# A change to a kernel

A Trainium2 kernel in raw Bass. Each change is traced through the code before it is run; then its result is given, and at the end why.

## The inputs

From the reference program:

~~~python
kernel_name = 'mk_lm_tower_d1_tok_ids1024_r4_59b096'
~~~

The reference program's inputs, by name, type and shape:

~~~text
x: int32 [16, 256]
L0_tok_W: float32 [256, 50257]
L0_attn_w_qkv: float32 [6, 256, 768]
L0_attn_w_out: float32 [6, 256, 256]
L0_attn_b_out: float32 [6, 256]
L0_attn_gamma: float32 [6, 256]
L0_attn_beta: float32 [6, 256]
L0_ffn_gate_w: float32 [256, 8]
L0_ffn_ew1: float32 [8, 256, 512]
L0_ffn_ew2: float32 [8, 256, 512]
L0_ffn_ew3: float32 [8, 512, 256]
L0_ffn_sw1: float32 [256, 512]
L0_ffn_sw2: float32 [256, 512]
L0_ffn_sw3: float32 [512, 256]
~~~

## The kernel

This version passes the check below. Parts that the changes do not touch are left out, as marked.

~~~python
from contextlib import ExitStack
import numpy as np
import concourse.bass as bass
from concourse import mybir
P = 128
def tower(nc, x_ids, tok_w, w_qkv, w_out, b_out, gamma, beta, gate_w, ew1, ew2, ew3, sw1, sw2, sw3, out):
    f32, f16, i32 = mybir.dt.float32, mybir.dt.float16, mybir.dt.int32
    ALU = mybir.AluOpType
    ACT = mybir.ActivationFunctionType
    AX = mybir.AxisListType
    NB, SEQ = x_ids.shape
    D, VOCAB = tok_w.shape
    DEPTH = w_qkv.shape[0]
    E, _, HID = ew1.shape
    TOK = NB * SEQ
    NT = TOK // P
    TB = SEQ // P
    KH = D // P
    HC = HID // P
    NE = E + 1
    ITEMS = DEPTH * NB
    EPS = 1e-5
    TOPK = 2
    SLOT_TILES = (TOK * TOPK + E * (P - 1)) // P + 1
    RING = 4
    assert SLOT_TILES % 2 == 0 and E * P > E * (P - 1)
    WS = 64.0
    KS = 4096.0
    PS = 256.0
    VCH = 512
    VBUF = 4
    VSTEP = VCH * VBUF
    VBLK = VCH // P
    STRETCH = 7
    VROWS = STRETCH * VSTEP
    NSTRETCH = -(-VOCAB // VROWS)
    def first_column(eng, step, j):
        v, last = step * VSTEP + j * VCH, VOCAB - VCH
        return eng.snap(v - (v > last) * (v - last)).with_bounds(min_val=0, max_val=last, guaranteed_mod_val=0, out_of_modulus=1)
    emb_rows = nc.dram_tensor("emb_rows", (VROWS, D), f32, kind="Internal").ap()
    x_rows = nc.dram_tensor("x_rows", (TOK + P, 2 * D), f16, kind="Internal").ap()
    acc_rows = nc.dram_tensor("acc_rows", (TOK + P, D), f32, kind="Internal").ap()
    slot_rows = nc.dram_tensor("slot_rows", (P * SLOT_TILES, 2), i32, kind="Internal").ap()
    h0_rows = nc.dram_tensor("h0_rows", (TOK, D), f32, kind="Internal").ap()
    def wait(eng, sem, value):
        if not (isinstance(value, int) and value <= 0):
            eng.wait_ge(sem, value)
    ctx = ExitStack()
    with ctx:
        def sb(name, shape, dt, where=ctx):
            return where.enter_context(nc.sbuf_tensor(name, shape, dt))
        def sem(name):
            return ctx.enter_context(nc.semaphore(name))
        X = sb("X", [P, NT, D], f32)
# ... lines 55 to 60 left out
        before = sb("before", [P, P], f16)
# ... lines 62 to 69 left out
        pb = [ctx.enter_context(nc.psum_tensor(f"bank{i}", [P, 512], f32)) for i in range(8)]
# ... lines 71 to 80 left out
        s_h0st = [sem(f"s_h0st{i}") for i in range(4)]
        s_reuse, s_passed = sem("s_reuse"), sem("s_passed")
        s_id, s_idmax, s_wstage, s_gap = sem("s_id"), sem("s_idmax"), sem("s_wstage"), sem("s_gap")
        s_st, s_stat, s_var, s_rstd, s_norm = sem("s_st"), sem("s_stat"), sem("s_var"), sem("s_rstd"), sem("s_norm")
        NG4 = NT // 4
        emb = ExitStack()
        VW = [sb(f"VW{i}", [P, KH, VCH], f32, emb) for i in range(VBUF)]
        VR = [sb(f"VR{i}", [P, VBLK, D], f32, emb) for i in range(VBUF)]
        FST = [sb(f"FST{i}", [P, KH * 2 * HID + HC * D], f32, emb) for i in range(2)]
# ... lines 90 to 94 left out
        WQKV = KH * 3 * D
        WL = WQKV + KH * D
        Wst = sb("Wst", [P, WL], f32, att)
        WSL = NB // 2
        WSN = WL // WSL
        Wsc = sb("Wsc", [P, WSN], f32, att)
        Wn = sb("Wn", [P, 2, WL], f16, att)
        Wc = sb("Wc", [P, 2, WL], f16, att)
        rows = sb("rows", [P, 2, 3, D], f32, att)
# ... lines 104 to 106 left out
        hf = sb("hf", [P, TB, D], f32, att)
        hhl = sb("hhl", [P, 2, TB, D], f16, att)
        hT = sb("hT", [P, 2, KH, SEQ], f16, att)
        EQ = sb("EQ", [P, KH, SEQ], f32, att)
        EQhl = sb("EQhl", [P, 2, KH, SEQ], f16, att)
        eqT = sb("eqT", [P, 2, TB, D], f16, att)
        EK = sb("EK", [P, TB, D], f32, att)
        khl = sb("khl", [P, 2, TB, D], f16, att)
        vT = sb("vT", [P, 2, KH, SEQ], f16, att)
        MT = sb("MT", [P, 2, KH, D], f16, att)
        PR = sb("PR", [P, 2, KH, D], f16, att)
# ... lines 118 to 120 left out
        s_rows = sem("s_rows")
        s_wsc, s_wnhi, s_wnlo = sem("s_wsc"), sem("s_wnhi"), sem("s_wnlo")
        s_wq, s_wk, s_wv, s_wo = sem("s_wq"), sem("s_wk"), sem("s_wv"), sem("s_wo")
        s_astat, s_amv, s_avar, s_arstd, s_xn = (sem(n) for n in ("s_astat", "s_amv", "s_avar", "s_arstd", "s_xn"))
        s_hg, s_hb, s_hhi, s_h, s_xb = (sem(n) for n in ("s_hg", "s_hb", "s_hhi", "s_h", "s_xb"))
        s_th, s_hT = sem("s_th"), sem("s_hT")
        s_q, s_qmax, s_nqmax, s_eq, s_eqhi, s_eqlo, s_tq, s_eqT, s_rzq = (
            sem(n) for n in ("s_q", "s_qmax", "s_nqmax", "s_eq", "s_eqhi", "s_eqlo", "s_tq", "s_eqT", "s_rzq"))
        s_k, s_kmax, s_nkmax, s_ek, s_rzk, s_rzks, s_khi, s_klo = (
            sem(n) for n in ("s_k", "s_kmax", "s_nkmax", "s_ek", "s_rzk", "s_rzks", "s_khi", "s_klo"))
        s_v, s_vhi, s_vlo = sem("s_v"), sem("s_vhi"), sem("s_vlo")
        s_m, s_mhi, s_mlo = sem("s_m"), sem("s_mhi"), sem("s_mlo")
        s_p, s_phi, s_plo = sem("s_p"), sem("s_phi"), sem("s_plo")
        s_o, s_x = sem("s_o"), sem("s_x")
        b_h, b_q, b_k, b_v, b_e, b_m, b_p, b_o = pb
        hT_ps = b_h[:, :].bitcast(f16).rearrange("p (a k n) -> p a k n", a=2, k=KH)
        eqT_ps = b_e[:, :].bitcast(f16).rearrange("p (a k n) -> p a k n", a=2, k=TB)
        q_ps = b_q[:, :].rearrange("p (k n) -> p k n", k=KH)
# ... lines 139 to 201 left out
        def stretches(eng):
            eng.wait_ge(s_idmax, 1)
            return eng.snap(eng.value_load(idmax[0:1, 0:1], min_val=0, max_val=VOCAB - 1) // VROWS + 1)
        def steps(eng):
            return eng.snap(stretches(eng) * STRETCH)
        def layer(u):
            return u // NB
        def seq(u):
            return u % NB
        def tiles(u):
            return X[:, bass.ds(seq(u) * TB, TB), :]
        def wview(w, part, j, k, c0, n):
            at = k * 3 * D + j * D + c0 if j < 3 else WQKV + k * D + c0
            return w[:, part, at:at + n]
        PARTS = [(0, 0), (0, 1), (1, 0)]
        def item_loop(eng, one, lead, prepare=False):
            for t in range(-lead, 1):
                one(t, prepare and t == 0)
            if not prepare:
                with eng.Fori(1, ITEMS - lead) as t:
                    one(t, False)
            else:
                with eng.Fori(1, NB // 2) as t:
                    one(t, True)
                with eng.Fori(NB // 2, NB) as t:
                    one(t, False)
                with eng.Fori(1, DEPTH - 1) as l:
                    with eng.Fori(0, NB // 2) as b:
                        one(eng.snap(l * NB + b), True)
                    with eng.Fori(NB // 2, NB) as b:
                        one(eng.snap(l * NB + b), False)
                with eng.Fori(ITEMS - NB, ITEMS - lead) as t:
                    one(t, False)
            for t in range(ITEMS - lead, ITEMS):
                one(t, False)
        EARLY = 2
        def have(u):
            return not isinstance(u, int) or 0 <= u < ITEMS
        @block.sync
        def _(sp):
# ... lines 242 to 244 left out
            def load_expert(e):
                if e >= 2:
                    sp.wait_ge(s_flo, e - 1)
                w1, w2, w3 = (ew1[e], ew2[e], ew3[e]) if e < E else (sw1, sw2, sw3)
                st = FST[e % 2]
                st12 = st[:, 0:FW12].rearrange("p (k w n) -> p k w n", k=KH, w=2)
                sp.dma_start(st12[:, :, 0, :], w1.rearrange("(k p) n -> p k n", p=P)).then_inc(s_fstage[e % 2], 16)
                sp.dma_start(st12[:, :, 1, :], w2.rearrange("(k p) n -> p k n", p=P)).then_inc(s_fstage[e % 2], 16)
                sp.dma_start(st[:, FW12:].rearrange("p (c n) -> p c n", c=HC),
                             w3.rearrange("(c p) n -> p c n", p=P)).then_inc(s_fstage[e % 2], 16)
# ... lines 255 to 257 left out
            def load(step, v0, j):
                if not isinstance(step, int):
                    sp.wait_ge(s_wtr[j], step)
                sp.dma_start(VW[j][:, :, :], src[:, :, bass.ds(v0, VCH)]).then_inc(s_wload[j], 16)
            for j in range(VBUF):
                load(0, j * VCH, j)
# ... lines 264 to 276 left out
            for l in range(DEPTH):
                if l:
                    sp.wait_ge(s_wsc, WSL * l)
                sp.dma_start(Wst[:, 0:WQKV].rearrange("p (k n) -> p k n", k=KH),
                             w_qkv[l].rearrange("(k p) n -> p k n", p=P)).then_inc(s_wstage, 16)
# ... lines 282 to 285 left out
                for r, v in enumerate((gamma, beta, b_out)):
                    sp.dma_start(rows[:, l % 2, r, :], v[l:l + 1, :].broadcast_to([P, D])).then_inc(s_rows, 16)
                sp.wait_ge(s_wnlo, WSL * (l + 1))
                for j, (used, ready) in enumerate(((s_q, s_wq), (s_k, s_wk), (s_v, s_wv), (s_p, s_wo))):
                    if l:
                        sp.wait_ge(used, NB * l)
# ... lines 292 to 295 left out
                    for a in range(2):
                        sp.dma_start(part(Wc, a), part(Wn, a)).then_inc(ready, 16)
            def load_h0(g):
                if g >= 2:
                    sp.wait_ge(s_h1, g - 1)
                sp.dma_start(h0b[:, g % 2, :, :], h0_rows.rearrange("(t p) d -> p t d", p=P)[:, 4 * g:4 * g + 4, :])\
                  .then_inc(s_h0ld[g % 2], 16)
# ... lines 303 to 315 left out
                             xhl[:, g % 2, :, :, :].rearrange("p t a d -> p t (a d)")).then_inc(s_xst[g % 2], 16)
            sp.wait_ge(s_scat, 16 * TOPK * NT)
            sp.dma_start(slots[:, :, :].rearrange("p t c -> p (t c)"), slot_rows.rearrange("(p t) c -> p (t c)", p=P)).then_inc(s_slots, 16)
            for g in range(NG4):
                sp.wait_ge(s_acc, 4 * (g + 1))
                sp.dma_start(acc_rows[g * 4 * P:(g + 1) * 4 * P, :].rearrange("(t p) d -> p t d", p=P),
                             X[:, 4 * g:4 * g + 4, :]).then_inc(s_accinit, 16)
            sp.wait_ge(s_sadd, 16 * SLOT_TILES)
            flat = out.rearrange("b s d -> (b s) d")
            for g in range(4):
                at = slice(g * TOK // 4, (g + 1) * TOK // 4)
                sp.dma_start(flat[at, :], acc_rows[at, :]).then_inc(s_out, 16)
            sp.wait_ge(s_out, 64)
        @block.gpsimd
        def _(pool):
            pool.memset(ident[:, :], 0.0).then_inc(s_id, 1)
            pool.memset(mhalf[:, :], -0.5)
            pool.wait_ge(s_id, 1)
            pool.affine_select(out=ident[:, :], in_=ident[:, :], compare_op=ALU.not_equal, fill=1.0, base=0,
                               pattern=[[-1, P]], channel_multiplier=1).then_inc(s_id, 1)
            pool.wait_ge(s_id, 2)
            pool.tensor_copy(ident16[:, :], ident[:, :])
            pool.memset(ones16[:, :], 1.0).then_inc(s_id, 1)
            pool.wait_ge(s_id, 3)
            pool.affine_select(out=before[:, :], in_=ones16[:, :], compare_op=ALU.is_gt, fill=0.0, base=0,
                               pattern=[[1, P]], channel_multiplier=-1).then_inc(s_const, 1)
            pool.memset(epst[:, :], EPS)
            pool.wait_ge(s_ids, 16)
            pool.sem_inc(s_reuse, 1)
            with pool.Fori(0, stretches(pool)) as q:
                for j in range(VBUF):
                    pool.wait_ge(s_wst[j], (q + 1) * (STRETCH * 16))
                pool.sem_inc(s_passed, 1)
                for t in range(NT):
                    pool.indirect_dma_start(out=X[:, t, :], out_offset=None, in_=emb_rows,
                                            in_offset=bass.IndirectOffsetOnAxis(ap=idx[:, t:t + 1], axis=0),
                                            bounds_check=VROWS - 1, oob_is_err=False)\
                        .then_inc(s_gath[t // 8], 16)
                for g in range(4):
                    pool.wait_ge(s_gath[g], (q + 1) * 128)
                pool.sem_inc(s_passed, 1)
                pool.tensor_scalar(idx[:, :], idx[:, :], -VROWS, None, ALU.add).then_inc(s_reuse, 1)
                pool.wait_ge(s_reuse, q + 2)
                pool.sem_inc(s_passed, 1)
            for g in range(4):
                pool.wait_ge(s_stat, 8 * (g + 1))
                v = mv[:, 8 * g:8 * g + 8, 1]
                pool.tensor_scalar(v, v, EPS, None, ALU.add).then_inc(s_var, 1)
                pool.wait_ge(s_var, g + 1)
                pool.tensor_tensor(rstd[:, 8 * g:8 * g + 8], v, mhalf[:, 0:8], ALU.pow).then_inc(s_rstd, 1)
            def cut(n):
                lo = bass.ds((n % WSL) * WSN, WSN)
                pool.wait_ge(s_wnhi, n + 1)
                pool.sem_inc(s_passed, 1)
                pool.tensor_tensor(Wn[:, 1, lo], Wsc[:, :], Wn[:, 0, lo], ALU.subtract).then_inc(s_wnlo, 1)
            for n in range(WSL):
                cut(n)
            def one(t, prep):
                u = t + 3
                if have(u):
                    pool.wait_ge(s_amv, u + 1)
                    pool.tensor_tensor(avar[:, :], amv[:, :, 1], epst[:, :], ALU.add).then_inc(s_avar, 1)
                    pool.wait_ge(s_avar, u + 1)
                    wait(pool, s_xn, u)
                    pool.tensor_tensor(arstd[:, :], avar[:, :], mhalf[:, 0:TB], ALU.pow).then_inc(s_arstd, 1)
                    pool.wait_ge(s_rows, 48 * (layer(u) + 1))
                    pool.wait_ge(s_xn, u + 1)
                    pool.sem_inc(s_passed, 1)
                    row = lambda r: rows[:, bass.ds(layer(u) % 2, 1), r, :].broadcast_to([P, TB, D])
                    pool.tensor_tensor(xn[:, :, :], xn[:, :, :], row(0), ALU.mult).then_inc(s_hg, 1)
                    pool.wait_ge(s_hg, u + 1)
                    wait(pool, s_th, u)
                    pool.sem_inc(s_passed, 1)
                    pool.tensor_tensor(hf[:, :, :], xn[:, :, :], row(1), ALU.add)
                    pool.tensor_tensor(hhl[:, 0, :, :], xn[:, :, :], row(1), ALU.add).then_inc(s_hhi, 1)
                    pool.wait_ge(s_hhi, u + 1)
                    pool.tensor_tensor(hhl[:, 1, :, :], hf[:, :, :], hhl[:, 0, :, :], ALU.subtract).then_inc(s_h, 1)
                    pool.tensor_tensor(tiles(u), tiles(u), row(2), ALU.add).then_inc(s_xb, 1)
                if prep:
                    cut(t + WSL if isinstance(t, int) else pool.snap(WSL * (layer(t) + 1) + t % WSL))
            item_loop(pool, one, 3, prepare=True)
            pool.wait_ge(s_x, NB + ITEMS)
            pool.iota(iota8[:, :], pattern=[[1, E]], base=0, channel_multiplier=0)
            pool.iota(iota_t[:, :], pattern=[[1, SLOT_TILES]], base=0, channel_multiplier=0)
            for c in range(TOPK):
                pool.iota(pay[:, c, :, 0], pattern=[[P, NT]], base=0, channel_multiplier=1)
            pool.iota(blank[:, :, 0], pattern=[[0, SLOT_TILES]], base=TOK, channel_multiplier=1)
            pool.memset(blank[:, :, 1], 0)
            pool.memset(zrow[:, :], 0.0).then_inc(s_ffnc, 1)
            def low(g):
                pool.wait_ge(s_fxhi, g + 1)
                pool.tensor_tensor(xhl[:, g % 2, :, 1, :], xf[:, g % 2, :, :], xhl[:, g % 2, :, 0, :], ALU.subtract).then_inc(s_fxlo, 1)
            for g in range(NG4):
                pool.wait_ge(s_stat, NT + 4 * (g + 1))
                v = mv[:, 4 * g:4 * g + 4, 1]
                pool.tensor_scalar(v, v, EPS, None, ALU.add).then_inc(s_var, 1)
                pool.wait_ge(s_var, 4 + g + 1)
                pool.tensor_tensor(rstd[:, 4 * g:4 * g + 4], v, mhalf[:, 0:4], ALU.pow).then_inc(s_rstd, 1)
                if g:
                    low(g - 1)
            low(NG4 - 1)
            pool.wait_ge(s_pay, 1)
            pool.wait_ge(s_blank, 16)
            for c in range(TOPK):
                for t in range(NT):
                    pool.indirect_dma_start(out=slot_rows, out_offset=bass.IndirectOffsetOnAxis(ap=sloti[:, 2, c, t:t + 1], axis=0),
                                            in_=pay[:, c, t, :], in_offset=None).then_inc(s_scat, 16)
            pool.wait_ge(s_slots, 16)
# ... lines 424 to 426 left out
            def gather(j):
                if j >= RING:
                    pool.wait_ge(s_tx, j - RING + 1)
                pool.indirect_dma_start(out=xg[j % RING], out_offset=None, in_=x_rows,
                                        in_offset=bass.IndirectOffsetOnAxis(ap=slots[:, j, 0:1], axis=0)).then_inc(s_xg[j % RING], 16)
            pool.wait_ge(s_texp, 1)
            for j in range(RING - 1):
                gather(j)
            for j in range(SLOT_TILES):
# ... lines 436 to 440 left out
                else:
                    pool.wait_ge(s_sadd, 16 * j)
                pool.indirect_dma_start(out=acc_rows, out_offset=bass.IndirectOffsetOnAxis(ap=slots[:, j, 0:1], axis=0),
                                        in_=yout[:, j % 2, :], in_offset=None, compute_op=ALU.add).then_inc(s_sadd, 16)
        @block.tensor
        def _(pe):
# ... lines 447 to 449 left out
            def chunk(step, j):
                pe.wait_ge(s_wload[j], (step + 1) * 16)
                if not (isinstance(step, int) and step == 0):
                    pe.wait_ge(s_wcp[j], step * 2)
                for v in range(VBLK):
                    for k in range(KH):
                        last = nc.tensor.transpose(pb[2 * j + v // 2][:, (v % 2) * D + k * P:(v % 2) * D + k * P + P],
                                                   VW[j][:, k, v * P:(v + 1) * P], ident[:, :])
                last.then_inc(s_wtr[j], 1)
            for j in range(VBUF):
                chunk(0, j)
            with pe.Fori(1, n) as step:
                for j in range(VBUF):
                    chunk(step, j)
            for j in range(VBUF):
                pe.wait_ge(s_wcp[j], n * 2)
            def product(dst, m, lhs, rhs, sem_):
                for o in range(m):
                    last = None
                    for i, (a, b) in enumerate(PARTS):
                        for k in range(2):
                            last = mm(dst[:, o, :], lhs(a, k, o), rhs(b, k), start=(i == 0 and k == 0), stop=(i == 2 and k == 1))
                last.then_inc(sem_, 1)
            def flip(dst, src, sem_):
                for a in range(2):
                    for k in range(2):
                        for t in range(2):
                            last = nc.tensor.transpose(dst[:, a, k, t * P:(t + 1) * P], src[:, a, t, k * P:(k + 1) * P], ident16[:, :])
                last.then_inc(sem_, 1)
            blk = lambda o: slice(o * P, (o + 1) * P)
            def one(t, prep):
                u = t + 1
                if have(u):
                    pe.wait_ge(s_hT, u + 1)
                    pe.wait_ge(s_wq, 32 * (layer(u) + 1))
                    wait(pe, s_eqhi, u)
                    product(q_ps, KH, lambda a, k, o: wview(Wc, a, 0, k, o * P, P), lambda b, k: hT[:, b, k, :], s_q)
                if have(t):
                    pe.wait_ge(s_eqT, t + 1)
                    pe.wait_ge(s_klo, t + 1)
                    wait(pe, s_mlo, t)
                    product(m_ps, KH, lambda a, k, o: eqT[:, a, k, blk(o)], lambda b, k: khl[:, b, k, :], s_m)
                if have(u):
                    pe.wait_ge(s_wk, 32 * (layer(u) + 1))
                    wait(pe, s_ek, u)
                    product(k_ps, TB, lambda a, k, o: hT[:, a, k, blk(o)], lambda b, k: wview(Wc, b, 1, k, 0, D), s_k)
                if have(t):
                    pe.wait_ge(s_mlo, t + 1)
                    pe.wait_ge(s_wo, 32 * (layer(t) + 1))
                    wait(pe, s_plo, t)
                    product(p_ps, KH, lambda a, k, o: MT[:, a, k, blk(o)], lambda b, k: wview(Wc, b, 3, k, 0, D), s_p)
                if have(u):
                    pe.wait_ge(s_wv, 32 * (layer(u) + 1))
                    wait(pe, s_vlo, u)
                    product(v_ps, KH, lambda a, k, o: wview(Wc, a, 2, k, o * P, P), lambda b, k: hT[:, b, k, :], s_v)
                if have(t + 2):
                    pe.wait_ge(s_h, t + 3)
                    wait(pe, s_hT, t + 2)
                    flip(hT_ps, hhl, s_th)
                if have(u):
                    pe.wait_ge(s_eqlo, u + 1)
                    wait(pe, s_eqT, u)
                    flip(eqT_ps, EQhl, s_tq)
                if have(t):
                    pe.wait_ge(s_plo, t + 1)
                    pe.wait_ge(s_vlo, t + 1)
                    wait(pe, s_x, t + NB)
                    product(o_ps, TB, lambda a, k, o: vT[:, a, k, blk(o)], lambda b, k: PR[:, b, k, :], s_o)
            item_loop(pe, one, 2)
            pe.wait_ge(s_x, NB + ITEMS)
            pe.wait_ge(s_gwlo, 1)
            def turn(g):
                pe.wait_ge(s_fxlo, g + 1)
                if g >= 2:
                    pe.wait_ge(s_xT, 2 * (g - 1))
                for a in range(2):
                    dst = pb[2 * (g % 2) + a][:, :].bitcast(f16).rearrange("p (k n) -> p k n", k=KH)
                    for k in range(KH):
                        for t in range(4):
                            last = nc.tensor.transpose(dst[:, k, t * P:(t + 1) * P], xhl[:, g % 2, t, a, k * P:(k + 1) * P], ident16[:, :])
                last.then_inc(s_fT, 1)
            def route(g):
                pe.wait_ge(s_xT, 2 * (g + 1))
                if g >= 2:
                    pe.wait_ge(s_gcp, g - 1)
                for t in range(4):
                    for i, (a, b) in enumerate(PARTS):
                        for k in range(KH):
                            last = mm(pb[4 + g % 2][:, t * E:(t + 1) * E], xT[:, a, k, (4 * g + t) * P:(4 * g + t + 1) * P],
                                      gwp[:, b, k, :], start=(i == 0 and k == 0), stop=(i == 2 and k == 1))
                last.then_inc(s_gate, 1)
            for g in range(NG4):
                turn(g)
                if g:
                    route(g - 1)
            route(NG4 - 1)
            pe.wait_ge(s_gcp, NG4)
            def ranks():
                pe.wait_ge(s_mask, 1)
                m = mask[:, :, :].rearrange("p t e -> p (t e)")
                mm(pb[6][:, 0:NT * E], before[:, :], m, start=True, stop=True)
                mm(pb[7][:, 0:NT * E], ones16[:, :], m, start=True, stop=True).then_inc(s_rank, 1)
            def cols(w, e, k, c0, n):
                if isinstance(e, int):
                    return w[:, e, k, c0:c0 + n]
                return w[:, :, :, :].rearrange("p e k n -> p (e k n)")[:, bass.ds(e + (k * w.shape[3] + c0), n)]
            def up(i, p, e, src):
                if not (isinstance(i, int) and i < 2):
                    pe.wait_ge(s_g, i - 1)
                for w in range(2):
                    for c in range(HC):
                        n_ = 0
                        for a, b in PARTS:
                            for k in range(KH):
                                last = mm(pb[2 * p + w][:, c * P:(c + 1) * P], cols((W12h, W12l)[a], e, k, w * HID + c * P, P),
                                          src(b, k), start=(n_ == 0), stop=(n_ == 5))
                                n_ += 1
                last.then_inc(s_h12, 1)
            def down(i, p, e):
                pe.wait_ge(s_glo, i + 1)
                if not isinstance(e, int) and not (isinstance(i, int) and i < NT + 2):
                    pe.wait_ge(s_yout, i - NT - 1)
                elif not (isinstance(i, int) and i < 2):
                    pe.wait_ge(s_acc, i - 1)
                n_ = 0
                for a, b in PARTS:
                    for c in range(HC):
                        last = mm(pb[4 + p][:, 0:D], gThl[:, p, a, c, :], cols((W3h, W3l)[b], e, c, 0, D), start=(n_ == 0), stop=(n_ == 11))
                        n_ += 1
                last.then_inc(s_y, 1)
            def up_shared(i, p):
                up(i, p, E, lambda b, k: xT[:, b, k, bass.ds(i * P, P)])
            up_shared(0, 0)
            up_shared(1, 1)
# ... lines 584 to 592 left out
            def which(j):
                e = pe.value_load(texp[0:1, bass.ds(j, 1)], min_val=0, max_val=E - 1)
                return pe.snap(e * (KH * 2 * HID)), pe.snap(e * (HC * D))
            def turn_slots(j, b, nth):
                p = b % 2
                pe.wait_ge(s_xg[b], 16 * nth)
                if not (isinstance(j, int) and j < 2):
                    pe.wait_ge(s_txcp, j - 1)
                dst = pb[6 + p][:, 0:D].bitcast(f16).rearrange("p (a k n) -> p a k n", a=2, k=KH)
                for a in range(2):
                    for k in range(KH):
                        last = nc.tensor.transpose(dst[:, a, k, :], xg[b][:, a * D + k * P:a * D + (k + 1) * P], ident16[:, :])
                last.then_inc(s_tx, 1)
            def up_slots(j, p, e):
                pe.wait_ge(s_txcp, j + 1)
                up(j + NT, p, e, lambda b, k: xTg[:, p, b, k, :])
# ... lines 609 to 634 left out
        def _(act):
            A = nc.scalar.activation
            def expert_high(e):
                act.wait_ge(s_fstage[e % 2], 48 * (e // 2 + 1))
                A(W12h[:, e, :, :].rearrange("p k n -> p (k n)"), FST[e % 2][:, 0:FW12], ACT.Copy, scale=WS)
                A(W3h[:, e, :, :].rearrange("p k n -> p (k n)"), FST[e % 2][:, FW12:], ACT.Copy, scale=WS).then_inc(s_fhi, 1)
# ... lines 641 to 643 left out
            def chunk(step, v0, j):
                act.wait_ge(s_wtr[j], step + 1)
                if not (isinstance(step, int) and step == 0):
                    act.wait_ge(s_wst[j], step * 16)
                A(VR[j][:, 0:2, :].rearrange("p a b -> p (a b)"), pb[2 * j][:, :], ACT.Copy).then_inc(s_wcp[j], 1)
                act.wait_ge(s_wcp[j], (step + 1) * 2)
                act.wait_ge(s_reuse, step // STRETCH + 1)
                act.dma_start(emb_rows[bass.ds(v0, VCH), :].rearrange("(v p) d -> p v d", p=P), VR[j][:, :, :]).then_inc(s_wst[j], 16)
            for j in range(VBUF):
                chunk(0, j * VCH, j)
# ... lines 654 to 657 left out
            for e in range(EARLY, NE):
                expert_high(e)
            def cut(n, l, s):
                at = bass.ds(s * WSN, WSN)
                act.wait_ge(s_wstage, 32 * (l + 1))
                wait(act, s_wnlo, n)
                A(Wsc[:, :], Wst[:, at], ACT.Copy, scale=WS).then_inc(s_wsc, 1)
                act.wait_ge(s_wsc, n + 1)
                if not (isinstance(l, int) and l == 0):
                    act.wait_ge(s_wo, 32 * l)
                A(Wn[:, 0, at], Wsc[:, :], ACT.Copy).then_inc(s_wnhi, 1)
            for n_ in range(WSL):
                cut(n_, 0, n_)
            def one(t, prep):
                u = t + 1
                if have(t):
                    act.wait_ge(s_v, t + 1)
                    wait(act, s_o, t)
                    A(vT[:, 0, :, :], v_ps, ACT.Copy, scale=1.0 / WS).then_inc(s_vhi, 1)
                if have(t):
                    act.wait_ge(s_m, t + 1)
                    act.wait_ge(s_rzq, t + 1)
                    wait(act, s_p, t)
                    for k in range(KH):
                        last = A(MT[:, 0, k, :], m_ps[:, k, :], ACT.Copy, scale=rzq[:, k:k + 1])
                    last.then_inc(s_mhi, 1)
                if have(u):
                    act.wait_ge(s_nqmax, u + 1)
                    wait(act, s_eqlo, u)
                    wait(act, s_rzq, u)
                    for k in range(KH):
                        last = A(EQ[:, k, :], q_ps[:, k, :], ACT.Exp, bias=nqmax[:, k:k + 1], scale=1.0 / WS, accum_out=zq[:, k:k + 1])
                    last.then_inc(s_eq, 1)
                    wait(act, s_tq, u)
                    for k in range(KH):
                        last = A(EQhl[:, 0, k, :], q_ps[:, k, :], ACT.Exp, bias=nqmax[:, k:k + 1], scale=1.0 / WS)
                    last.then_inc(s_eqhi, 1)
                    act.wait_ge(s_nkmax, u + 1)
                    wait(act, s_klo, u)
                    for k in range(TB):
                        last = A(EK[:, k, :], k_ps[:, k, :], ACT.Exp, bias=nkmax[:, k:k + 1], scale=1.0 / WS, accum_out=zk[:, k:k + 1])
                    last.then_inc(s_ek, 1)
                if have(t):
                    act.wait_ge(s_p, t + 1)
                    wait(act, s_o, t)
                    A(PR[:, 0, :, :], p_ps, ACT.Copy, scale=PS / (KS * WS)).then_inc(s_phi, 1)
                if have(u):
                    act.wait_ge(s_rzks, u + 1)
                    wait(act, s_m, u)
                    for k in range(TB):
                        last = A(khl[:, 0, k, :], EK[:, k, :], ACT.Copy, scale=rzks[:, k:k + 1])
                    last.then_inc(s_khi, 1)
                if have(t + 2):
                    act.wait_ge(s_th, t + 3)
                    A(hT[:, :, :, :], hT_ps, ACT.Copy).then_inc(s_hT, 1)
                if have(u):
                    act.wait_ge(s_tq, u + 1)
                    A(eqT[:, :, :, :], eqT_ps, ACT.Copy).then_inc(s_eqT, 1)
                if prep:
                    l = layer(t) + 1
                    cut(t + WSL if isinstance(t, int) else act.snap(WSL * l + t % WSL), l, t % WSL)
            item_loop(act, one, 2, prepare=True)
            act.wait_ge(s_gw, 16)
            A(gwp[:, 0, :, :], gw[:, :, :], ACT.Copy).then_inc(s_gwhi, 1)
            def turned(g):
                act.wait_ge(s_fT, g + 1)
                for a in range(2):
                    A(xT[:, a, :, g * 4 * P:(g + 1) * 4 * P],
                      pb[2 * (g % 2) + a][:, :].bitcast(f16).rearrange("p (k n) -> p k n", k=KH), ACT.Copy).then_inc(s_xT, 1)
            for g in range(NG4):
                act.wait_ge(s_xf, g + 1)
                if g >= 2:
                    act.wait_ge(s_fT, g - 1)
                    act.wait_ge(s_xst[g % 2], 16 * (g // 2))
                A(xhl[:, g % 2, :, 0, :], xf[:, g % 2, :, :], ACT.Copy).then_inc(s_fxhi, 1)
                if g:
                    turned(g - 1)
            turned(NG4 - 1)
            act.wait_ge(s_gap, 1)
            A(gexp[:, :], gap[:, :], ACT.Exp).then_inc(s_gexp, 1)
            for w in range(2):
                act.wait_ge(s_xst[w], 16 * NG4 // 2)
            def gate(i, p, between=None):
                act.wait_ge(s_h12, i + 1)
                if not (isinstance(i, int) and i < 2):
                    act.wait_ge(s_g, i - 1)
                A(silu[:, p, :, :], pb[2 * p][:, :].rearrange("p (c n) -> p c n", c=HC), ACT.Silu, scale=1.0 / WS).then_inc(s_silu, 1)
                if between:
                    between()
                act.wait_ge(s_g, i + 1)
                if not (isinstance(i, int) and i < 2):
                    act.wait_ge(s_y, i - 1)
                A(gThl[:, p, 0, :, :], gT32[:, p, :, :], ACT.Copy).then_inc(s_ghi, 1)
            gate(0, 0)
            gate(1, 1)
            with act.Fori(1, NT // 2) as h:
                i = act.snap(h * 2)
                gate(i, 0)
                gate(act.snap(i + 1), 1)
            def turned_slots(j, p):
                act.wait_ge(s_tx, j + 1)
                A(xTg[:, p, :, :, :], pb[6 + p][:, 0:D].bitcast(f16).rearrange("p (a k n) -> p a k n", a=2, k=KH), ACT.Copy)\
                    .then_inc(s_txcp, 1)
            turned_slots(0, 0)
            with act.Fori(0, SLOT_TILES // 2 - 1) as h:
                j = act.snap(h * 2)
                gate(j + NT, 0, lambda: turned_slots(j + 1, 1))
                gate(j + NT + 1, 1, lambda: turned_slots(j + 2, 0))
            gate(SLOT_TILES - 2 + NT, 0, lambda: turned_slots(SLOT_TILES - 1, 1))
            gate(SLOT_TILES - 1 + NT, 1)
        @block.vector
        def _(dve):
            V = nc.vector
            dve.wait_ge(s_idrow, 16)
            V.tensor_reduce(idmax[:, 0:1], idrow[:, :], AX.X, ALU.max).then_inc(s_idmax, 1)
            dve.wait_ge(s_idmax, 1)
            def expert_low(e):
                dve.wait_ge(s_fstage[e % 2], 48 * (e // 2 + 1))
                dve.wait_ge(s_fhi, e + 1)
                V.scalar_tensor_tensor(W12l[:, e, :, :].rearrange("p k n -> p (k n)"), FST[e % 2][:, 0:FW12], WS,
                                       W12h[:, e, :, :].rearrange("p k n -> p (k n)"), ALU.mult, ALU.subtract)
                V.scalar_tensor_tensor(W3l[:, e, :, :].rearrange("p k n -> p (k n)"), FST[e % 2][:, FW12:], WS,
                                       W3h[:, e, :, :].rearrange("p k n -> p (k n)"), ALU.mult, ALU.subtract).then_inc(s_flo, 1)
            for e in range(EARLY):
                expert_low(e)
            n = steps(dve)
            def chunk(step, j):
                dve.wait_ge(s_wtr[j], step + 1)
                if not (isinstance(step, int) and step == 0):
                    dve.wait_ge(s_wst[j], step * 16)
                V.tensor_copy(VR[j][:, 2:4, :].rearrange("p a b -> p (a b)"), pb[2 * j + 1][:, :]).then_inc(s_wcp[j], 1)
            for j in range(VBUF):
                chunk(0, j)
            with dve.Fori(1, n) as step:
                for j in range(VBUF):
                    chunk(step, j)
            for e in range(EARLY, NE):
                expert_low(e)
            for g in range(4):
                dve.wait_ge(s_gath[g], (n // STRETCH) * 128)
                for t in range(8 * g, 8 * g + 8):
                    V.bn_stats(stats[:, t % 8, :], X[:, t, :]).then_inc(s_st, 1)
                dve.wait_ge(s_st, 8 * (g + 1))
                for t in range(8 * g, 8 * g + 8):
                    V.bn_aggr(mv[:, t, :], stats[:, t % 8:t % 8 + 1, :]).then_inc(s_stat, 1)
                dve.wait_ge(s_h0st[g], 16)
                dve.wait_ge(s_rstd, g + 1)
                for t in range(8 * g, 8 * g + 8):
                    last = V.tensor_scalar(X[:, t, :], X[:, t, :], mv[:, t, 0:1], rstd[:, t:t + 1], ALU.subtract, ALU.mult)
                    if t % TB == TB - 1:
                        last.then_inc(s_x, 1)
            def norm(u):
                dve.wait_ge(s_arstd, u + 1)
                wait(dve, s_hhi, u)
                for k in range(TB):
                    last = V.tensor_scalar(xn[:, k, :], X[:, bass.ds(seq(u) * TB + k, 1), :].rearrange("p a n -> p (a n)"),
                                           amv[:, k, 0:1], arstd[:, k:k + 1], ALU.subtract, ALU.mult)
                last.then_inc(s_xn, 1)
            def add(t):
                dve.wait_ge(s_o, t + 1)
                dve.wait_ge(s_xb, t + 1)
                V.scalar_tensor_tensor(tiles(t), o_ps, 1.0 / PS, tiles(t), ALU.mult, ALU.add).then_inc(s_x, 1)
            def one(t, prep):
                u, w = t + 1, t + 3
                if have(t - 1):
                    add(t - 1)
                if have(t):
                    dve.wait_ge(s_vhi, t + 1)
                    V.scalar_tensor_tensor(vT[:, 1, :, :], v_ps, 1.0 / WS, vT[:, 0, :, :], ALU.mult, ALU.subtract).then_inc(s_vlo, 1)
                if have(u):
                    dve.wait_ge(s_q, u + 1)
                    V.tensor_reduce(qmax[:, :], q_ps, AX.X, ALU.max).then_inc(s_qmax, 1)
                    dve.wait_ge(s_qmax, u + 1)
                    wait(dve, s_eqhi, u)
                    V.tensor_scalar(nqmax[:, :], qmax[:, :], -1.0 / WS, None, ALU.mult).then_inc(s_nqmax, 1)
                if have(w):
                    dve.wait_ge(s_x, w + 1)
                    for k in range(TB):
                        V.bn_stats(stats[:, k, :], X[:, bass.ds(seq(w) * TB + k, 1), :].rearrange("p a n -> p (a n)")).then_inc(s_astat, 1)
                if have(t):
                    dve.wait_ge(s_mhi, t + 1)
                    if have(w):
                        dve.wait_ge(s_astat, (w + 1) * TB)
                        wait(dve, s_avar, w)
                    for k in range(KH):
                        last = V.scalar_tensor_tensor(MT[:, 1, k, :], m_ps[:, k, :], rzq[:, k:k + 1], MT[:, 0, k, :], ALU.mult, ALU.subtract)
                    last.then_inc(s_mlo, 1)
                if have(w):
                    if not have(t):
                        dve.wait_ge(s_astat, (w + 1) * TB)
                        wait(dve, s_avar, w)
                    for k in range(TB):
                        last = V.bn_aggr(amv[:, k, :], stats[:, k:k + 1, :])
                    last.then_inc(s_amv, 1)
                if have(u):
                    dve.wait_ge(s_k, u + 1)
                    V.tensor_reduce(kmax[:, :], k_ps, AX.X, ALU.max).then_inc(s_kmax, 1)
                    dve.wait_ge(s_kmax, u + 1)
                    V.tensor_scalar(nkmax[:, :], kmax[:, :], -1.0 / WS, None, ALU.mult).then_inc(s_nkmax, 1)
                    dve.wait_ge(s_eqhi, u + 1)
                    V.reciprocal(rzq[:, :], zq[:, :]).then_inc(s_rzq, 1)
                    V.tensor_tensor(EQhl[:, 1, :, :], EQ[:, :, :], EQhl[:, 0, :, :], ALU.subtract).then_inc(s_eqlo, 1)
                    dve.wait_ge(s_ek, u + 1)
                    V.reciprocal(rzk[:, :], zk[:, :]).then_inc(s_rzk, 1)
                    dve.wait_ge(s_rzk, u + 1)
                    V.tensor_scalar(rzks[:, :], rzk[:, :], KS, None, ALU.mult).then_inc(s_rzks, 1)
                if have(t):
                    dve.wait_ge(s_phi, t + 1)
                    V.scalar_tensor_tensor(PR[:, 1, :, :], p_ps, PS / (KS * WS), PR[:, 0, :, :], ALU.mult, ALU.subtract).then_inc(s_plo, 1)
                if have(u):
                    dve.wait_ge(s_rzks, u + 1)
                    dve.wait_ge(s_khi, u + 1)
                    for k in range(TB):
                        last = V.scalar_tensor_tensor(khl[:, 1, k, :], EK[:, k, :], rzks[:, k:k + 1], khl[:, 0, k, :], ALU.mult, ALU.subtract)
                    last.then_inc(s_klo, 1)
                if have(w):
                    norm(w)
            item_loop(dve, one, 3)
            add(ITEMS - 1)
            dve.wait_ge(s_x, NB + ITEMS)
            def gates_out(g):
                dve.wait_ge(s_gate, g + 1)
                V.tensor_copy(gates[:, 4 * g:4 * g + 4, :], pb[4 + g % 2][:, 0:4 * E].rearrange("p (t e) -> p t e", t=4)).then_inc(s_gcp, 1)
            dve.wait_ge(s_gwhi, 1)
            V.tensor_tensor(gwp[:, 1, :, :], gw[:, :, :], gwp[:, 0, :, :], ALU.subtract).then_inc(s_gwlo, 1)
            def add_h0(g):
                x4 = X[:, 4 * g:4 * g + 4, :]
                dve.wait_ge(s_h0ld[g % 2], 16 * (g // 2 + 1))
                V.tensor_tensor(x4, x4, h0b[:, g % 2, :, :], ALU.add).then_inc(s_h1, 1)
                dve.wait_ge(s_h1, g + 1)
                half = 4 * (g % 2)
                for t in range(4):
                    V.bn_stats(stats[:, half + t, :], X[:, 4 * g + t, :]).then_inc(s_st, 1)
                dve.wait_ge(s_st, NT + 4 * (g + 1))
                for t in range(4):
                    V.bn_aggr(mv[:, 4 * g + t, :], stats[:, half + t:half + t + 1, :]).then_inc(s_stat, 1)
            add_h0(0)
            for g in range(NG4):
                if g + 1 < NG4:
                    add_h0(g + 1)
                dve.wait_ge(s_rstd, 4 + g + 1)
                if g >= 2:
                    dve.wait_ge(s_fxlo, g - 1)
                for t in range(4):
                    last = V.tensor_scalar(xf[:, g % 2, t, :], X[:, 4 * g + t, :], mv[:, 4 * g + t, 0:1], rstd[:, 4 * g + t:4 * g + t + 1],
                                           ALU.subtract, ALU.mult)
                last.then_inc(s_xf, 1)
                if g >= 2:
                    gates_out(g - 2)
            gates_out(NG4 - 2)
            gates_out(NG4 - 1)
            count = [0]
            def link(ins):
                count[0] += 1
                ins.then_inc(s_route, 1)
                dve.wait_ge(s_route, count[0])
            dve.wait_ge(s_gcp, NG4)
            for w in range(2):
                dve.wait_ge(s_xst[w], 16 * NG4 // 2)
            for t in range(NT):
                last = V.max(top8[:, t, :], gates[:, t, :])
            link(last)
            for t in range(NT):
# ... lines 921 to 924 left out
            link(V.tensor_copy(iota8f[:, :], iota8[:, :]))
            V.tensor_tensor(gap[:, :], top8[:, :, 1], top8[:, :, 0], ALU.subtract).then_inc(s_gap, 1)
            dve.wait_ge(s_gexp, 1)
            link(V.tensor_scalar(gden[:, :], gexp[:, :], 1.0, None, ALU.add))
# ... lines 929 to 936 left out
            def gated(i, p):
                dve.wait_ge(s_silu, i + 1)
                if not (isinstance(i, int) and i < 2):
                    dve.wait_ge(s_ghi, i - 1)
                V.scalar_tensor_tensor(gT32[:, p, :, :], pb[2 * p + 1][:, :].rearrange("p (c n) -> p c n", c=HC), 1.0 / WS,
                                       silu[:, p, :, :], ALU.mult, ALU.mult).then_inc(s_g, 1)
            def glow(i, p):
                dve.wait_ge(s_ghi, i + 1)
                V.tensor_tensor(gThl[:, p, 1, :, :], gT32[:, p, :, :], gThl[:, p, 0, :, :], ALU.subtract).then_inc(s_glo, 1)
            def share(i, p):
                dve.wait_ge(s_y, i + 1)
                x = X[:, bass.ds(i, 1), :].rearrange("p a n -> p (a n)")
                V.scalar_tensor_tensor(x, pb[4 + p][:, 0:D], 1.0 / WS, x, ALU.mult, ALU.add).then_inc(s_acc, 1)
            for i in range(2):
# ... lines 951 to 969 left out
            while step < E:
                V.tensor_copy(ends[:, 1 - at, 0:step], ends[:, at, 0:step])
                link(V.tensor_tensor(ends[:, 1 - at, step:], ends[:, at, step:], ends[:, at, 0:E - step], ALU.add))
                at, step = 1 - at, 2 * step
            link(V.tensor_tensor(ends[:, 2, :], ends[:, at, :], ends[:, 4, :], ALU.subtract))
            link(V.tensor_scalar(ends[:, 3, :], ends[:, 2, :], float(P), None, ALU.mult))
            link(V.tensor_tensor(scan[:, 1 - src, :, :], scan[:, src, :, :], totals[:, :, :], ALU.subtract))
            link(V.tensor_tensor(place[:, :, :], place[:, :, :], scan[:, 1 - src, :, :], ALU.add))
            link(V.tensor_tensor(place[:, :, :], place[:, :, :], ends[:, 3:4, :].broadcast_to(shape), ALU.add))
# ... lines 979 to 1002 left out
            def weigh(j, p):
                dve.wait_ge(s_y, j + NT + 1)
                if not (isinstance(j, int) and j < 2):
                    dve.wait_ge(s_sadd, (j - 1) * 16)
                w = slots[:, bass.ds(j, 1), 1:2].bitcast(f32).rearrange("p a n -> p (a n)")
                V.tensor_scalar(yout[:, p, :], pb[4 + p][:, 0:D], w, None, ALU.mult).then_inc(s_yout, 1)
            def pair(j, first=False):
                gated(j + NT, 0)
                if not first:
                    weigh(j - 1, 1)
                glow(j + NT, 0)
                gated(j + NT + 1, 1)
                weigh(j, 0)
                glow(j + NT + 1, 1)
# ... lines 1017 to 1021 left out
_INS = ["x", "L0_tok_W", "L0_attn_w_qkv", "L0_attn_w_out", "L0_attn_b_out", "L0_attn_gamma", "L0_attn_beta",
        "L0_ffn_gate_w", "L0_ffn_ew1", "L0_ffn_ew2", "L0_ffn_ew3", "L0_ffn_sw1", "L0_ffn_sw2", "L0_ffn_sw3"]
def kernel(**inputs):
# ... lines 1025 to 1028 left out
    for name in _INS:
        a = np.ascontiguousarray(inputs[name])
        arrays[f"in_{name}"] = a
        args.append(nc.dram_tensor(f"in_{name}", a.shape, mybir.dt.from_np(a.dtype), kind="ExternalInput").ap())
    shape = (*inputs["x"].shape, inputs["L0_tok_W"].shape[0])
    args.append(nc.dram_tensor("out_rows", shape, mybir.dt.float32, kind="ExternalOutput").ap())
# ... lines 1035 to 1037 left out
~~~

## The check

Each version is built for the chip and then run in the instruction-level simulator with its race detector on. The run must end, and the outputs must be finite and agree with the reference within bounds. A version can fail by a data race, a semaphore race, a deadlock, NaN or inf, wrong values, a read of memory that it has not written, or a refusal by the build. The simulator fills memory that was never written with NaN and refuses most reads of bytes that still belong to an earlier tile.

## Change 1, to the kernel above

~~~diff
--- before.py
+++ after.py
@@ -357,19 +357,19 @@
                 pool.tensor_scalar(idx[:, :], idx[:, :], -VROWS, None, ALU.add).then_inc(s_reuse, 1)
                 pool.wait_ge(s_reuse, q + 2)
                 pool.sem_inc(s_passed, 1)
+            def cut(n):
+                lo = bass.ds((n % WSL) * WSN, WSN)
+                pool.wait_ge(s_wnhi, n + 1)
+                pool.sem_inc(s_passed, 1)
+                pool.tensor_tensor(Wn[:, 1, lo], Wsc[:, :], Wn[:, 0, lo], ALU.subtract).then_inc(s_wnlo, 1)
             for g in range(4):
                 pool.wait_ge(s_stat, 8 * (g + 1))
                 v = mv[:, 8 * g:8 * g + 8, 1]
                 pool.tensor_scalar(v, v, EPS, None, ALU.add).then_inc(s_var, 1)
                 pool.wait_ge(s_var, g + 1)
                 pool.tensor_tensor(rstd[:, 8 * g:8 * g + 8], v, mhalf[:, 0:8], ALU.pow).then_inc(s_rstd, 1)
-            def cut(n):
-                lo = bass.ds((n % WSL) * WSN, WSN)
-                pool.wait_ge(s_wnhi, n + 1)
-                pool.sem_inc(s_passed, 1)
-                pool.tensor_tensor(Wn[:, 1, lo], Wsc[:, :], Wn[:, 0, lo], ALU.subtract).then_inc(s_wnlo, 1)
-            for n in range(WSL):
-                cut(n)
+                for n in range(WSL * max(g - 1, 0) // 3, WSL * g // 3):
+                    cut(n)
             def one(t, prep):
                 u = t + 3
                 if have(u):
@@ -493,6 +493,10 @@
                     pe.wait_ge(s_wk, 32 * (layer(u) + 1))
                     wait(pe, s_ek, u)
                     product(k_ps, TB, lambda a, k, o: hT[:, a, k, blk(o)], lambda b, k: wview(Wc, b, 1, k, 0, D), s_k)
+                if have(t + 2):
+                    pe.wait_ge(s_h, t + 3)
+                    wait(pe, s_hT, t + 2)
+                    flip(hT_ps, hhl, s_th)
                 if have(t):
                     pe.wait_ge(s_mlo, t + 1)
                     pe.wait_ge(s_wo, 32 * (layer(t) + 1))
@@ -502,10 +506,6 @@
                     pe.wait_ge(s_wv, 32 * (layer(u) + 1))
                     wait(pe, s_vlo, u)
                     product(v_ps, KH, lambda a, k, o: wview(Wc, a, 2, k, o * P, P), lambda b, k: hT[:, b, k, :], s_v)
-                if have(t + 2):
-                    pe.wait_ge(s_h, t + 3)
-                    wait(pe, s_hT, t + 2)
-                    flip(hT_ps, hhl, s_th)
                 if have(u):
                     pe.wait_ge(s_eqlo, u + 1)
                     wait(pe, s_eqT, u)
@@ -709,6 +709,8 @@
                     last.then_inc(s_khi, 1)
                 if have(t + 2):
                     act.wait_ge(s_th, t + 3)
+                    if have(u):
+                        act.wait_ge(s_v, u + 1)
                     A(hT[:, :, :, :], hT_ps, ACT.Copy).then_inc(s_hT, 1)
                 if have(u):
                     act.wait_ge(s_tq, u + 1)
@@ -793,13 +795,19 @@
                     chunk(step, j)
             for e in range(EARLY, NE):
                 expert_low(e)
-            for g in range(4):
+            def first_stats(g):
                 dve.wait_ge(s_gath[g], (n // STRETCH) * 128)
+                if g:
+                    dve.wait_ge(s_stat, 8 * g)
                 for t in range(8 * g, 8 * g + 8):
                     V.bn_stats(stats[:, t % 8, :], X[:, t, :]).then_inc(s_st, 1)
                 dve.wait_ge(s_st, 8 * (g + 1))
                 for t in range(8 * g, 8 * g + 8):
                     V.bn_aggr(mv[:, t, :], stats[:, t % 8:t % 8 + 1, :]).then_inc(s_stat, 1)
+            first_stats(0)
+            for g in range(4):
+                if g < 3:
+                    first_stats(g + 1)
                 dve.wait_ge(s_h0st[g], 16)
                 dve.wait_ge(s_rstd, g + 1)
                 for t in range(8 * g, 8 * g + 8):
@@ -861,6 +869,8 @@
                     V.reciprocal(rzk[:, :], zk[:, :]).then_inc(s_rzk, 1)
                     dve.wait_ge(s_rzk, u + 1)
                     V.tensor_scalar(rzks[:, :], rzk[:, :], KS, None, ALU.mult).then_inc(s_rzks, 1)
+                if have(w):
+                    norm(w)
                 if have(t):
                     dve.wait_ge(s_phi, t + 1)
                     V.scalar_tensor_tensor(PR[:, 1, :, :], p_ps, PS / (KS * WS), PR[:, 0, :, :], ALU.mult, ALU.subtract).then_inc(s_plo, 1)
@@ -870,8 +880,6 @@
                     for k in range(TB):
                         last = V.scalar_tensor_tensor(khl[:, 1, k, :], EK[:, k, :], rzks[:, k:k + 1], khl[:, 0, k, :], ALU.mult, ALU.subtract)
                     last.then_inc(s_klo, 1)
-                if have(w):
-                    norm(w)
             item_loop(dve, one, 3)
             add(ITEMS - 1)
             dve.wait_ge(s_x, NB + ITEMS)
~~~

### Trace

1. Hunks, in order.
   - Pool: `cut` is defined earlier, and its first calls move into the four-group `rstd` loop (mv, rstd, Wsc, Wn, s_wnhi, s_wnlo).
   - PE: `flip(hT_ps, hhl, s_th)` moves ahead of products p and v (bank b_h).
   - ACT: the hT copy gains `act.wait_ge(s_v, u + 1)`.
   - DVE: `first_stats` runs one group ahead, with an added s_stat wait (stats, mv, X).
   - DVE: `norm(w)` moves before the plo and klo work (xn, amv, arstd).

2. Cut ranges. The gates `g < 4` and `8 * g` give NT=32. A group ends with `t % TB`; SEQ=256 gives TB=2, NB=16 and WSL=8, consistent with two b_e halves of one bank. g=0: range(0,0). g=1: range(0,2). g=2: range(2,5). g=3: range(5,8). All eight cuts occur once and in order.

3. Can an early cut deadlock? Pool's cut 0 waits s_wnhi 1. ACT's cut 0 waits s_wstage 32, with no wnlo wait; cut 1 waits wnlo 1, which pool's cut 0 gives. Pool's rstd for g=2 now follows cuts 0 and 1. DVE's norm of g=2 waits s_rstd 3, but ACT's printed cut lines need nothing from it. `first_stats(3)` runs after the norm of g=1, needing s_rstd 2, which pool issues before any cut. So even a demand for s_stat 32 is met. The sync lines before the Wst load are partly left out; no printed line makes them depend on s_rstd or s_x.

4. Do early cuts write bytes still in use from `emb`? Pool writes Wn[:,1] after s_stat 16, and DVE issued every `expert_low` before those statistics. Pool itself has waited s_wst for all VR stores, and ACT's s_wnhi lies behind its `expert_high` calls. The printed readers of FST, VW and VR are finished.

5. Statistics lookahead. stats has eight slots reused per group. `first_stats(1)` waits s_stat 8, so group 0's bn_aggr reads are complete; groups 2 and 3 wait 16 and 24. s_st targets remain 8, 16, 24, 32. Meanwhile pool changes mv tiles 0..7 while DVE writes tiles 8..15, which are disjoint. X of group g is normalized only after s_h0st[g] and s_rstd g+1, and each group's bn_stats wait s_gath[g]. The s_x order is unchanged, and item 0's later reuse of stats is behind s_rstd 4, hence s_stat 32.

6. hT is single-buffered. Does the earlier flip let ACT overwrite it while products read it? PE order is now q(u), m(t), k(u), flip(t+2), p(t), v(u). s_th t+3 no longer covers v(u). ACT's added wait s_v u+1 does, and the Trainium skill's TensorE page says matmuls complete in program order, so q(u) and k(u) are covered too.
   - t=-2: u=-1, no reader, no wait.
   - t=-1: u=0, wait s_v 1 before item 1 is copied.
   - t=5: item 7 waits s_v 7, which is v(6).
   - t=ITEMS-3: u=ITEMS-2, waited.
   - t=ITEMS-2: no flip.

7. hT_ps and hhl. The flip of t+2 keeps `wait(pe, s_hT, t + 2)`, so the earlier copy has left b_h. Pool overwrites hhl for the next item only after s_th. Bank b_h holds only this transpose, so no open accumulation group is disturbed.

8. Cycle through the flip? PE iteration t waits s_h t+3: item t+2, pool one(t-1). That needs DVE norm(t+2) in iteration t-1, behind s_ek t+1, which needs k(t) in PE iteration t-1. Pool's s_th t+2 is the flip in PE iteration t-1. Pool's one(t-2) cut needs ACT iteration t-2 finished. All lie earlier than the waiting flip.

9. Cycle through the new ACT wait? v(u) needs p(t), hence s_mlo t+1 and s_plo t, from DVE iterations t and t-1. MT's high half is written early in ACT iteration t. It also needs s_vlo u, whose s_vhi is ACT's first action in iteration t. s_wv for a layer needs only previous-layer products. No dependency leads back to the hT copy.

10. Earlier norm(w), w=t+3. It waits s_arstd t+4 and s_hhi t+3. The latter is pool one(t-1), needing flip(t+1) in PE iteration t-1. s_arstd follows pool's possible cut in one(t-1), which needs ACT iteration t-1: v(t), p(t-1), eqT flip(t). Those need plo up to item t-2 and klo up to item t-1, both from DVE iteration t-2 or before. Neither plo(t) nor klo(t+1), now behind norm, is required.

11. norm's data: s_hhi protects xn, s_arstd implies amv was computed, and its X tile was covered by the s_x w+1 wait before bn_stats. Pool's xb write follows s_xn w+1. The khl operation keeps its s_rzks and s_khi waits.

12. Every printed hazard closes. The riskiest new access is ACT's hT overwrite after the early flip, closed by `act.wait_ge(s_v, u + 1)`. Residual doubt lies in the left-out sync lines before Wst. The forecast is a pass.

Verdict before the run: it passes the check (chance of passing: 90 in 100).

### Result

The version passed the check.

## Why change 1 passed

A near version failed with a data race:

~~~text
RaceCondition: Single-core race (core 0)
WRITE(hT) without proper synchronization with prior op READ(hT) which is PE instruction #275, but this WRITE is only synchronized with PE instructions through #264.
Prior Instruction I-2032 :  PE Matmult out=[dt.float32@bank3_set+256:[[512, 128], [1, 256]]] in=[dt.float16@hT_set:[[1024, 128], [1, 256]], dt.float16@Wc_set+2688:[[4096, 128], [1, 128]]] start_tensor_calc=False stop_tensor_calc=False tile_size=(128, 128) tile_position=(0, 0) 
[cut]
~~~

From that version to this one:

~~~diff
--- before.py
+++ after.py
@@ -710,4 +710,6 @@
                 if have(t + 2):
                     act.wait_ge(s_th, t + 3)
+                    if have(u):
+                        act.wait_ge(s_v, u + 1)
                     A(hT[:, :, :, :], hT_ps, ACT.Copy).then_inc(s_hT, 1)
                 if have(u):
~~~

Moving `flip(hT_ps, hhl, s_th)` ahead of products p and v means that `act.wait_ge(s_th, t + 3)` no longer covers v(u). That product still reads the single `hT` buffer, and ACT's next `A(hT[:, :, :, :], hT_ps, ACT.Copy)` would overwrite it. Before the change, v(u) was issued before the flip, so waiting for s_th covered it. Now `act.wait_ge(s_v, u + 1)` does. Matmuls complete in program order (TensorE page), so q(u) and k(u) are covered as well.

The near version lacks exactly that wait. Its message names a WRITE of hT against a PE read that writes bank3+256. `b_v` is bank 3. The Wc offset 2688 is 2048 (low part) + 512 (j=2) + 128 (second block), so the read belongs to product v.

The write is ordered only through #264, and #275 is eleven instructions later. The eleventh matmul of v has o=1, a=1, k=0, which is that operand. So #264 is likely the last transpose of the flip at t=-1, where p is skipped because `have(t)` is false. The rule comes from the message and the code: s_th vouches only for PE work up to the instruction that increments it.

On a chip. No chip run of this version is shown, and a pass in the simulator leaves that open.

The trace in hindsight. The forecast was right. Step 6 decided it: it asked whether the earlier flip exposes v(u), and closed that with the added s_v wait, the same line whose absence the near run reports. Step 9 says too much with "only previous-layer products": `s_wv` also waits for the layer's own cuts through `sp.wait_ge(s_wnlo, WSL * (l + 1))`, and those cuts are issued in earlier iterations or before the loop, so no cycle follows. Recounted: the cut ranges 0, 2, 3 and 3 sum to WSL=8, and at t=5 the wait s_v 7 is v(6). Steps 8 to 10, on cycles through the flip, the new wait and the earlier norm, are borne out by the run ending. Step 3 partly rested on left-out sync lines before the Wst load; the pass settles that doubt too for this checker.

To carry over. When a producer's flip or transpose moves ahead of a product that still reads the single destination buffer, check that a wait of the overwriting engine covers that last reader, for example through the reader's own semaphore, since the producer's semaphore no longer covers it.
